# A change to a kernel

A Trainium2 kernel in raw Bass. Each change is traced through the code before it is run; then its result is given, and at the end why.

## The inputs

From the reference program:

~~~python
kernel_name = 'mk_xattn_ffn_d1_seqx_r4_e6dd6f'
~~~

The reference program's inputs, by name, type and shape:

~~~text
x: float32 [32, 128, 512]
ctx_2048: float32 [32, 128, 512]
mask_Bx1xSxS_fk0: float32 [32, 1, 128, 128]
L0_xattn_Wq: float32 [512, 512]
L0_xattn_Wk: float32 [512, 512]
L0_xattn_Wv: float32 [512, 512]
L0_xattn_Wo: float32 [512, 512]
L0_xattn_gate: float32 [1, 32, 1, 1]
L0_ffn_router_w: float32 [8, 512]
L0_ffn_w1: float32 [8, 704, 512]
L0_ffn_w2: float32 [8, 512, 352]
~~~

## The kernel

This version passes the check below. Parts that the changes do not touch are left out, as marked.

~~~python
from contextlib import ExitStack
import numpy as np
import concourse.bass as bass
from concourse import mybir
F32, F32R, F16 = mybir.dt.float32, mybir.dt.float32r, mybir.dt.float16
BF16, I32, U32 = mybir.dt.bfloat16, mybir.dt.int32, mybir.dt.uint32
ALU, ACT, AX = mybir.AluOpType, mybir.ActivationFunctionType, mybir.AxisListType
P = 128
NB = 32
T = NB * P
D = 512
NC_ = D // P
NH = 32
HD = D // NH
NE = 8
F = 352
FCH = [(0, 128), (128, 128), (256, 96)]
WS = 64.0
YS = 16.0
EPS = 1e-5
PAIRS = NH // 2
GROUPS = NH // 4
VW = HD + 1
VC = 32
LB = 4
SLOTS = 2 * T // P + NE - 1
TAB = 16
TERMS = ((0, 0), (0, 1), (1, 0))
STACK_AT = (7, 8, 9, 10, 11, 12, 13, 15)
class Batch:
    def __init__(self, it, off, unroll=2):
        self.it, self.off, self.unroll = it, off, unroll
        self.n = unroll * it + off
        self.par = off % 2
    def shift(self, d):
        return Batch(self.it, self.off + d, self.unroll)
    def use(self, buffers):
        return self.unroll // buffers * self.it + self.off // buffers
class Event:
    def __init__(self, sem, per=1):
        self.sem, self.per = sem, per
    def at(self, batch, k=None):
        value = self.per * batch.n + (self.per if k is None else k)
        return max(value, 0) if isinstance(value, int) else value
class ListRows:
    def __init__(self, sem):
        self.sem = sem
    def at(self, batch):
        return 32 * batch.n + 16 * NE
class Loaded:
    def __init__(self, sems):
        self.sems = sems
    def sem(self, batch):
        return self.sems[batch.off % len(self.sems)]
    def at(self, batch):
        value = 16 * batch.use(len(self.sems)) + 16
        return max(value, 0) if isinstance(value, int) else value
def attention_phase(nc, ctx, dram, keep):
    def sb(name, shape, dt):
        return ctx.enter_context(nc.sbuf_tensor(name, shape, dt))
    def ps(name, shape, dt):
        return ctx.enter_context(nc.psum_tensor(name, shape, dt))
    def ev(name, per=1):
        return Event(keep["semaphores"].enter_context(nc.semaphore(name)), per)
    def ld(name, n):
        return Loaded([keep["semaphores"].enter_context(nc.semaphore(f"{name}{k}")) for k in range(n)])
# ... lines 67 to 69 left out
    iot, slot, tiles, ends, ex, begin, valid, at, exi, ati = keep["slots"]
# ... lines 71 to 90 left out
    t1 = sb("t1", [P, D], F32)
    t2 = sb("t2", [P, D], F32)
    t3 = sb("t3", [P, D], F32)
    identf = t3[:, 0:P]
    qs = sb("qs", [P, NH, 4, HD], F16)
    ks = sb("ks", [P, NH, 4, HD], F16)
# ... lines 97 to 140 left out
    def half(bank):
        return bank[:, :].bitcast(F16).rearrange("p (a n) -> p a n", a=8)
# ... lines 143 to 157 left out
    q_t1, q_t2, q_r, q_hi, q_lo = (ev(n) for n in ("q_t1", "q_t2", "q_r", "q_hi", "q_lo"))
    k_t1, k_t2, k_r, k_hi, k_lo = (ev(n) for n in ("k_t1", "k_t2", "k_r", "k_hi", "k_lo"))
# ... lines 160 to 174 left out
    r_gap, r_ex, r_weigh = ev("r_gap"), ev("r_ex"), ev("r_weigh", 3)
    r_sel, r_wsel, r_row = (ev(n) for n in ("r_sel", "r_wsel", "r_row"))
    f_p, f_c, f_pos, f_cnt, f_step = ev("f_p"), ev("f_c"), ev("f_pos"), ev("f_cnt"), ev("f_step", 4)
    block = ctx.enter_context(nc.Block())
    A0 = Batch(0, 0)
    def whole(n):
        return isinstance(n.n, int) and n.n == 0
    def walk(eng, step, first, last):
        def near(b, lacks):
            step(b, *(None if d in lacks else b.shift(d) for d in (-2, -1, 1, 2)))
        first(Batch(0, 0))
        near(Batch(0, 0), (-2, -1))
        near(Batch(0, 1), (-2,))
        near(Batch(0, 2), ())
        near(Batch(0, 3), ())
        with eng.Fori(0, NB // 2 - 3) as it:
            near(Batch(it, 4), ())
            near(Batch(it, 5), ())
        near(Batch(0, NB - 2), (2,))
        near(Batch(0, NB - 1), (1, 2))
        last(Batch(0, NB - 1))
    def heads(t):
        return t[:, :].rearrange("p (h d) -> p h d", d=HD)
    def twice(t):
        return heads(t).unsqueeze(2).to_broadcast([P, NH, 2, HD])
    def slice_of(n, part):
        return w1s[:, bass.ds(n.n, 1), part, :].rearrange("p a n -> p (a n)")
    def m_bank():
        return md[0][:, :].bitcast(BF16)[:, 0:2 * P].rearrange(
            "p (a n) -> p a n", a=2)
    @block.sync
    def _(sp):
        def load_x(n):
            source = dram["x"](n)
            sp.wait_ge(x_n.sem, x_n.at(n.shift(-2)))
            sp.dma_start(xin[:, n.par, :], source).then_inc(x_in.sem(n), 16)
        def load_residual(n):
            source = dram["x"](n)
            sp.wait_ge(x_2.sem, x_2.at(n.shift(-2)))
            sp.dma_start(xres[:, n.par, :], source).then_inc(xr_in.sem(n), 16)
# ... lines 215 to 248 left out
        def step(b, c, d, n, m):
            if m:
                load_x(m)
            if n:
                load_c(n)
                load_m(n)
            load_residual(b)
            if d:
                store(d)
            if n:
                load_w(n)
        def last(n):
            for used in (v_p, av_p):
                sp.wait_ge(used.sem, used.at(n))
            for e in range(len(keep["w2f"])):
                sp.dma_start(keep["w2f"][e][:, 0:2, :], dram["w2a"][e]).then_inc(keep["w2_in"][e], 16)
                sp.dma_start(keep["w2f"][e][0:96, 2, :], dram["w2b"][e]).then_inc(keep["w2_in"][e], 16)
            store(n)
        walk(sp, step, lambda b: None, last)
        sp.wait_ge(out_st.sem(Batch(0, NB - 1)), out_st.at(Batch(0, NB - 1)))
        sp.wait_ge(h2_st.sem(Batch(0, NB - 1)), h2_st.at(Batch(0, NB - 1)))
    @block.gpsimd
    def _(pool):
# ... lines 272 to 292 left out
        const(pool.iota(posi[:, 0:1], pattern=[[1, 1]], base=0, channel_multiplier=1))
        const(pool.tensor_copy(tok[:, 0:1], posi[:, 0:1]))
        const(pool.tensor_scalar(tok[:, 1:2], tok[:, 0:1], -1.0, float(P - 1), ALU.mult, ALU.add))
        const(pool.tensor_scalar(ebase[:, :], iota8[:, :], float(T), None, ALU.mult))
        const(pool.memset(count[:, :], 0.0))
        padding = on[:, :].bitcast(I32).rearrange("p (t q n) -> p t q n", t=2, n=2)
        pool.memset(on[:, :], 0.0).then_inc(pad_c.sem, 1)
        pool.wait_ge(pad_c.sem, 1)
        pool.iota(padding[:, :, :, 0], pattern=[[0, 2], [1, P]], base=0, channel_multiplier=0).then_inc(pad_on.sem, 1)
        def stage_a(n):
            pool.wait_ge(x_ve.sem, x_ve.at(n))
            pool.tensor_tensor(mv[:, 0, 3:4], mv[:, 0, 2:3], mhalf[:, :], ALU.pow).then_inc(x_rs.sem, 1)
        def x_low(n):
            pool.wait_ge(x_hi.sem, x_hi.at(n))
            pool.tensor_tensor(xcs[:, 1, :], nat[:, :], xcs[:, 0, :], ALU.subtract).then_inc(x_lo.sem, 1)
        def rotate(n, t, e1, e2, er, eh, el, high, rest):
            pool.wait_ge(e1.sem, e1.at(n))
            pool.wait_ge(e2.sem, e2.at(n))
            pool.tensor_tensor(t[:, :], t[:, :], t2[:, :], ALU.add).then_inc(er.sem, 1)
            pool.wait_ge(eh.sem, eh.at(n))
            pool.wait_ge(er.sem, er.at(n))
            pool.tensor_tensor(rest, twice(t), high, ALU.subtract).then_inc(el.sem, 1)
        def step(b, c, d, n, m):
            if m:
                stage_a(m)
            if n:
                rotate(n, t1, q_t1, q_t2, q_r, q_hi, q_lo, qs[:, :, 0:2, :], qs[:, :, 2:4, :])
                rotate(n, t3, k_t1, k_t2, k_r, k_hi, k_lo, ks[:, :, 0:4:2, :], ks[:, :, 1:4:2, :])
            if d:
                norm_h(d)
            w_slice(b)
            if m:
                x_low(m)
            if c:
                enter_lists(c)
        def w_slice(n):
            pool.wait_ge(w_hi.sem, w_hi.at(n))
            pool.tensor_tensor(slice_of(n, 1), wst[:, :], slice_of(n, 0),
                               ALU.subtract).then_inc(w_lo.sem, 1)
        def norm_h(n):
            pool.wait_ge(h_ve.sem, h_ve.at(n))
            pool.tensor_tensor(mv[:, 1, 3:4], mv[:, 1, 2:3], mhalf[:, :], ALU.pow).then_inc(h_rs.sem, 1)
        def enter_lists(n):
            pool.wait_ge(f_pos.sem, f_pos.at(n))
            pool.wait_ge(r_row.sem, r_row.at(n))
            pool.wait_ge(list_held.sem, list_held.at(n.shift(-1)))
            pool.tensor_tensor(held[:, 1:2], held[:, 2:3], held[:, 2:3], ALU.add).then_inc(list_held.sem, 1)
            if whole(n):
                pool.wait_ge(list_pad.sem(n), list_pad.at(n))
            for e in range(NE if whole(n) else 2):
                pool.indirect_dma_start(
                    out=dram["lists"], out_offset=bass.IndirectOffsetOnAxis(ap=posi[:, e:e + 1], axis=0),
                    in_=row[:, e, :], in_offset=None).then_inc(list_st.sem, 16)
        def first(n):
            stage_a(n)
            rotate(n, t1, q_t1, q_t2, q_r, q_hi, q_lo, qs[:, :, 0:2, :], qs[:, :, 2:4, :])
            rotate(n, t3, k_t1, k_t2, k_r, k_hi, k_lo, ks[:, :, 0:4:2, :], ks[:, :, 1:4:2, :])
            stage_a(n.shift(1))
            x_low(n.shift(1))
        def last(n):
            pool.wait_ge(w_lo.sem, w_lo.at(n))
            pool.iota(iot, pattern=[[1, SLOTS]], base=0, channel_multiplier=0).then_inc(iot_d.sem, 1)
            norm_h(n)
            enter_lists(n.shift(-1))
            enter_lists(n)
        walk(pool, step, first, last)
        pool.wait_ge(list_st.sem, list_st.at(Batch(0, NB - 1)))
    @block.scalar
    def _(act):
        def x_high(n):
            act.wait_ge(x_n.sem, x_n.at(n))
            act.wait_ge(x_tp.sem, x_tp.at(n.shift(-1)))
            act.activation(xcs[:, 0, :], nat[:, :], ACT.Copy).then_inc(x_hi.sem, 1)
# ... lines 366 to 378 left out
        def x_turned(n):
            act.wait_ge(x_tp.sem, x_tp.at(n))
            act.wait_ge(v_p.sem, v_p.at(n.shift(-1)))
            act.activation(xT[:, :, :, :].rearrange("p a c n -> p (a c) n"), half(ma[0]),
                           ACT.Copy).then_inc(x_T.sem, 1)
        def ak_high(n):
            act.wait_ge(ak_p.sem, ak_p.at(n))
            act.wait_ge(stk_t.sem, stk_t.at(n.shift(-1)))
            act.activation(aks[:, :, 0:4:2, :], twice(ma[1]), ACT.Copy, scale=1 / WS).then_inc(ak_hi.sem, 1)
        def adapter_values(n):
            act.wait_ge(av_p.sem, av_p.at(n))
            act.wait_ge(av_pe.sem, av_pe.at(n.shift(-2)))
            act.activation(vv[:, n.par, 1, :, 0:HD], heads(ma[1]), ACT.Copy, scale=1 / WS).then_inc(av_v.sem, 1)
        def mask_hi(n):
            act.wait_ge(m_in.sem(n), m_in.at(n))
            act.wait_ge(t_pe.sem, t_pe.at(n.shift(-2)))
            act.activation(mskp[:, n.par, 0, :], msk[:, n.par, :], ACT.Copy).then_inc(m_hi.sem, 1)
        def q_high(n):
            act.wait_ge(q_r.sem, q_r.at(n))
            act.wait_ge(stk_t.sem, stk_t.at(n.shift(-1)))
            act.activation(qs[:, :, 0:2, :], twice(t1), ACT.Copy).then_inc(q_hi.sem, 1)
        def k_high(n):
            act.wait_ge(k_r.sem, k_r.at(n))
            act.wait_ge(stk_t.sem, stk_t.at(n.shift(-1)))
            act.activation(ks[:, :, 0:4:2, :], twice(t3), ACT.Copy).then_inc(k_hi.sem, 1)
        def own_values(n):
            act.wait_ge(v_p.sem, v_p.at(n))
            act.wait_ge(av_pe.sem, av_pe.at(n.shift(-2)))
            act.activation(vv[:, n.par, 0, :, 0:HD], heads(ma[0]), ACT.Copy, scale=1 / WS).then_inc(v_v.sem, 1)
        def stack_out(n, g):
            act.wait_ge(t_pe.sem, t_pe.at(n.shift(-1), 2 * g + 2))
            act.wait_ge(stk_t.sem, stk_t.at(n, g + 1))
            bank, pairs = half(ma[g % 2]), slice(2 * g, 2 * g + 2)
            for j in range(2):
                r = slice(64 * j, 64 * j + 64)
                act.activation(qz[r, pairs, j, :], bank[r, 0:2], ACT.Copy)
            keys = bank[:, 2:6].rearrange("p (k a) n -> p k a n", k=2)
            act.activation(kk[:, :, pairs, :], keys, ACT.Copy).then_inc(stk_o.sem, 1)
        def exps(n, u):
            path = u % 2
            act.wait_ge(t_pe.sem, t_pe.at(n, u + 1))
            act.wait_ge(av_pe.sem, av_pe.at(n, u - 1))
            act.activation(pr[:, path, :, :], st[path][:, :, :], ACT.Exp).then_inc(p_ex.sem, 1)
        def values_T(n, o):
            act.wait_ge(av_pe.sem, av_pe.at(n, 4 * o + 4))
            act.wait_ge(v_back.sem, v_back.at(n, o))
            act.activation(avT[:, :, :], av[o % 2][:, :, :], ACT.Copy).then_inc(v_T.sem, 1)
        def w_slice(n):
            act.wait_ge(w_in.sem(n), w_in.at(n))
            act.activation(slice_of(n, 0), wst[:, :], ACT.Copy, scale=WS)
            act.activation(wst[:, :], wst[:, :], ACT.Copy, scale=WS).then_inc(w_hi.sem, 1)
        def out_hi(n):
            act.wait_ge(n_o.sem, n_o.at(n))
            act.wait_ge(h_tp.sem, h_tp.at(n.shift(-1)))
            act.wait_ge(h2_st.sem(n.shift(-1)), h2_st.at(n.shift(-1)))
            act.activation(ohs[:, 0, :], on[:, :], ACT.Copy).then_inc(o_hi.sem, 1)
        def out_T(n):
            act.wait_ge(o_tp.sem, o_tp.at(n))
            act.wait_ge(o_p.sem, o_p.at(n.shift(-1)))
            act.activation(oT[:, :, :, :].rearrange("p a c n -> p (a c) n"), half(md[0]),
                           ACT.Copy).then_inc(o_T.sem, 1)
        def h_high(n):
            act.wait_ge(h_n.sem, h_n.at(n))
            act.wait_ge(o_tp.sem, o_tp.at(n))
            act.activation(ohs[:, 0, :], nat[:, :], ACT.Copy).then_inc(h_hi.sem, 1)
        def h_transposed(n):
            act.wait_ge(h_tp.sem, h_tp.at(n))
            act.wait_ge(r_p.sem, r_p.at(n.shift(-1)))
            act.activation(hT[:, :, :, :].rearrange("p a c n -> p (a c) n"), half(md[0]), ACT.Copy).then_inc(h_T.sem, 1)
        def router_exp(n):
            act.wait_ge(r_gap.sem, r_gap.at(n))
            act.activation(gap[:, 1:2], gap[:, 0:1], ACT.Exp, scale=1 / WS).then_inc(r_ex.sem, 1)
        def step(b, c, d, n, m):
            if n:
                ctx_hi(n)
                mask_hi(n)
            if d:
                out_hi(d)
            for u in range(2 * GROUPS):
                exps(b, u)
                if u == 0 and d:
                    out_T(d)
                if u == 2:
                    if n:
                        q_high(n)
                    if c:
                        router_exp(c)
                    w_slice(b)
                if u == 3 and n:
                    k_high(n)
                if u == 4 and n:
                    ak_high(n)
                if u >= 5 and u % 4 == 1:
                    values_T(b, u // 4 - 1)
                if u == 5 and d:
                    h_high(d)
                if u == 6 and d:
                    h_transposed(d)
                if u == 9 and m:
                    x_high(m)
                if n and u in STACK_AT:
                    stack_out(n, STACK_AT.index(u))
            values_T(b, 3)
            if n:
                own_values(n)
                adapter_values(n)
            if m:
                x_turned(m)
        def first(n):
            mask_hi(n)
            x_turned(n)
            ctx_hi(n)
            q_high(n)
            k_high(n)
            ak_high(n)
            x_high(n.shift(1))
            for g in range(GROUPS):
                stack_out(n, g)
            own_values(n)
            adapter_values(n)
            x_turned(n.shift(1))
        def last(n):
            router_exp(n.shift(-1))
            out_hi(n)
            out_T(n)
            h_high(n)
            h_transposed(n)
            router_exp(n)
        walk(act, step, first, last)
    @block.vector
    def _(dve):
        def ctx_lo(n):
            dve.wait_ge(c_hi.sem, c_hi.at(n))
            dve.tensor_tensor(cT[:, 1, :, :].rearrange("p c n -> p (c n)"), cin[:, :],
                              cT[:, 0, :, :].rearrange("p c n -> p (c n)"), ALU.subtract).then_inc(c_lo.sem, 1)
        def mask_lo(n):
            dve.wait_ge(m_hi.sem, m_hi.at(n))
            dve.tensor_tensor(mskp[:, n.par, 1, :], msk[:, n.par, :], mskp[:, n.par, 0, :].bitcast(F32),
                              ALU.subtract).then_inc(m_lo.sem, 1)
        def x_low(n):
            dve.wait_ge(x_hi.sem, x_hi.at(n))
            dve.tensor_tensor(xcs[:, 1, :], nat[:, :], xcs[:, 0, :], ALU.subtract).then_inc(x_lo.sem, 1)
        def stats_x(n):
            dve.wait_ge(x_in.sem(n), x_in.at(n))
            dve.bn_stats(stat[:, 0, 0:6], xin[:, n.par, :]).then_inc(x_part.sem, 1)
            dve.wait_ge(x_part.sem, x_part.at(n, 1))
            dve.memset(held[:, 0:1], 0.0)
            dve.bn_aggr(mv[:, 0, 0:2], stat[:, 0, 0:6]).then_inc(x_part.sem, 1)
            dve.wait_ge(x_part.sem, x_part.at(n, 2))
            dve.tensor_scalar(mv[:, 0, 2:3], mv[:, 0, 1:2], EPS, None, ALU.add).then_inc(x_ve.sem, 1)
        def norm_x(n):
            dve.wait_ge(x_rs.sem, x_rs.at(n))
            dve.wait_ge(h_hi.sem, h_hi.at(n.shift(-3)))
            dve.wait_ge(h_lo.sem, h_lo.at(n.shift(-3)))
            dve.tensor_scalar(nat[:, :], xin[:, n.par, :], mv[:, 0, 0:1], mv[:, 0, 3:4], ALU.subtract,
                              ALU.mult).then_inc(x_n.sem, 1)
# ... lines 535 to 541 left out
        for k, n in enumerate((0, 1, 2, 3)):
# ... lines 543 to 549 left out
            dve.scalar_tensor_tensor(out=wts[n][:, :, 1, :], in0=keep["stage"](n), scalar=WS,
                                     in1=wts[n][:, :, 0, :], op0=ALU.mult, op1=ALU.subtract).then_inc(wt_lo.sem, 1)
        dve.wait_ge(act_c.sem, 2)
        dve.scalar_tensor_tensor(out=rw[:, :, 1, :], in0=rwf[:, :, :], scalar=WS, in1=rw[:, :, 0, :],
                                 op0=ALU.mult, op1=ALU.subtract).then_inc(dve_c.sem, 1)
        dve.wait_ge(const_in.sem(A0), const_in.at(A0.shift(2)))
        def ak_low(n):
            dve.wait_ge(ak_hi.sem, ak_hi.at(n))
            for j in range(2):
                i = dve.scalar_tensor_tensor(out=aks[:, :, 2 * j + 1, :], in0=heads(ma[1]), scalar=1 / WS,
                                             in1=aks[:, :, 0, :], op0=ALU.mult, op1=ALU.subtract)
            i.then_inc(ak_lo.sem, 1)
        def rotate(n, tab, bank, t, proj, e1, e2, free):
            dve.wait_ge(proj.sem, proj.at(n))
            free()
            cos = rope[:, tab, :].unsqueeze(1).to_broadcast([P, NH, HD])
            dve.tensor_tensor(heads(t), heads(bank), cos, ALU.mult).then_inc(e1.sem, 1)
            for j in range(2):
                a, z = slice(8 * j, 8 * j + 8), slice(8 - 8 * j, 16 - 8 * j)
                sin = rope[:, tab + 1, a].unsqueeze(1).to_broadcast([P, NH, HD // 2])
                i = dve.tensor_tensor(heads(t2)[:, :, a], heads(bank)[:, :, z], sin, ALU.mult)
            i.then_inc(e2.sem, 1)
        def rotate_q(n):
            def free():
                dve.wait_ge(q_lo.sem, q_lo.at(n.shift(-1)))
                dve.wait_ge(q_hi.sem, q_hi.at(n.shift(-1)))
                dve.wait_ge(k_r.sem, k_r.at(n.shift(-1)))
            rotate(n, 0, ma[0], t1, q_p, q_t1, q_t2, free)
        def rotate_k(n):
            def free():
                dve.wait_ge(k_lo.sem, k_lo.at(n.shift(-1)))
                dve.wait_ge(k_hi.sem, k_hi.at(n.shift(-1)))
                dve.wait_ge(q_r.sem, q_r.at(n))
            rotate(n, 2, ma[1], t3, k_p, k_t1, k_t2, free)
# ... lines 584 to 611 left out
        def normal(n, o):
            bank = av[o % 2][:, :, :].rearrange("p (a g) (j c) -> p a (g j) c", a=2, c=VC)
            dve.wait_ge(v_back.sem, v_back.at(n, o + 1))
            dve.reciprocal(rc[:, :, :], bank[:, :, :, HD]).then_inc(n_rc.sem, 1)
            dve.wait_ge(n_rc.sem, n_rc.at(n, o + 1))
            dve.tensor_tensor(rc[:, 1, :], rc[:, 1, :], tg[:, 8 * o:8 * o + 8], ALU.mult).then_inc(n_rg.sem, 1)
            dve.wait_ge(n_rg.sem, n_rg.at(n, o + 1))
            dve.tensor_tensor(part2[:, :, :, :], bank[:, :, :, 0:HD],
                              rc[:, :, :].unsqueeze(3).to_broadcast([P, 2, 8, HD]), ALU.mult).then_inc(n_o2.sem, 1)
            dve.wait_ge(n_o2.sem, n_o2.at(n, o + 1))
            if o == 0:
                if whole(n):
                    dve.wait_ge(list_pad.sem(n), list_pad.at(n))
                dve.wait_ge(o_hi.sem, o_hi.at(n.shift(-1)))
                dve.wait_ge(o_lo.sem, o_lo.at(n.shift(-1)))
            dve.tensor_tensor(heads(on)[:, 8 * o:8 * o + 8, :], part2[:, 0, :, :], part2[:, 1, :, :],
                              ALU.add).then_inc(n_o.sem, 1)
        def out_low(n):
            dve.wait_ge(o_hi.sem, o_hi.at(n))
            dve.tensor_tensor(ohs[:, 1, :], on[:, :], ohs[:, 0, :], ALU.subtract).then_inc(o_lo.sem, 1)
        def residual(n):
# ... lines 633 to 642 left out
            dve.wait_ge(h_part.sem, h_part.at(n, 2))
            dve.tensor_scalar(mv[:, 1, 2:3], mv[:, 1, 1:2], EPS, None, ALU.add).then_inc(h_ve.sem, 1)
        def norm_h(n, x_batch):
            dve.wait_ge(h_rs.sem, h_rs.at(n))
            if x_batch:
                dve.wait_ge(x_hi.sem, x_hi.at(x_batch))
                dve.wait_ge(x_lo.sem, x_lo.at(x_batch))
            dve.tensor_scalar(nat[:, :], x2[:, :], mv[:, 1, 0:1], mv[:, 1, 3:4], ALU.subtract,
                              ALU.mult).then_inc(h_n.sem, 1)
        def h_low(n):
            dve.wait_ge(h_hi.sem, h_hi.at(n))
            dve.tensor_tensor(ohs[:, 1, :], nat[:, :], ohs[:, 0, :], ALU.subtract).then_inc(h_lo.sem, 1)
        def router_logits(n):
            dve.wait_ge(r_p.sem, r_p.at(n))
            dve.tensor_copy(lg[:, :], md[1][:, 0:NE]).then_inc(r_lg.sem, 1)
        def router_top(n):
            dve.wait_ge(r_lg.sem, r_lg.at(n))
            dve.memset(held[:, 0:1], 0.0)
            dve.max(top[:, :], lg[:, :]).then_inc(r_pick.sem, 1)
            dve.wait_ge(r_pick.sem, r_pick.at(n, 1))
            dve.tensor_tensor(gap[:, 0:1], top[:, 1:2], top[:, 0:1], ALU.subtract).then_inc(r_gap.sem, 1)
            for k in range(2):
                dve.tensor_scalar(key[:, k, :], lg[:, :], top[:, k:k + 1], -float(NE), ALU.is_equal,
                                  ALU.mult).then_inc(r_pick.sem, 1)
                dve.wait_ge(r_pick.sem, r_pick.at(n, 2 + 4 * k))
                dve.tensor_tensor(key[:, k, :], key[:, k, :], iota8[:, :], ALU.add).then_inc(r_pick.sem, 1)
                dve.wait_ge(r_pick.sem, r_pick.at(n, 3 + 4 * k))
                if k:
                    dve.scalar_tensor_tensor(out=key[:, k, :], in0=oh[:, 0, :], scalar=2.0 * NE,
                                             in1=key[:, k, :], op0=ALU.mult, op1=ALU.add).then_inc(r_pick.sem, 1)
                    dve.wait_ge(r_pick.sem, r_pick.at(n, 8))
                dve.tensor_reduce(lowest[:, k:k + 1], key[:, k, :], AX.X, ALU.min).then_inc(r_pick.sem, 1)
                dve.wait_ge(r_pick.sem, r_pick.at(n, 4 + 5 * k))
                dve.tensor_scalar(oh[:, k, :], iota8[:, :], -float(NE), lowest[:, k:k + 1], ALU.add,
                                  ALU.is_equal).then_inc(r_pick.sem, 1)
                dve.wait_ge(r_pick.sem, r_pick.at(n, 5 + 5 * k))
            dve.wait_ge(f_p.sem, f_p.at(n.shift(-1)))
            dve.tensor_tensor(sel[:, :], oh[:, 0, :], oh[:, 1, :], ALU.add).then_inc(r_sel.sem, 1)
        def router_counts(n):
            dve.wait_ge(f_p.sem, f_p.at(n))
            dve.tensor_tensor(pos[:, :], ma[0][:, 0:NE], count[:, :], ALU.add).then_inc(f_c.sem, 1)
            dve.wait_ge(f_c.sem, f_c.at(n))
            dve.tensor_tensor(count[:, :], ma[0][:, NE:2 * NE], count[:, :], ALU.add).then_inc(f_cnt.sem, 1)
        def router_weights(n):
            dve.wait_ge(r_ex.sem, r_ex.at(n))
            dve.tensor_scalar(gap[:, 2:3], gap[:, 1:2], 1.0, None, ALU.add).then_inc(r_weigh.sem, 1)
            if whole(n):
                dve.wait_ge(r_weigh.sem, r_weigh.at(n, 1))
                dve.reciprocal(gap[:, 3:4], gap[:, 2:3]).then_inc(r_weigh.sem, 1)
                dve.wait_ge(r_weigh.sem, r_weigh.at(n, 2))
                dve.tensor_tensor(w2nd[:, :], gap[:, 1:2], gap[:, 3:4], ALU.mult).then_inc(r_weigh.sem, 1)
                dve.tensor_scalar(wsel[:, :], oh[:, 0, :], gap[:, 3:4], None, ALU.mult).then_inc(r_wsel.sem, 1)
                dve.tensor_copy(row[:, :, :].bitcast(I32)[:, :, 0], tok[:, 0:1].to_broadcast([P, NE]))
                dve.wait_ge(r_weigh.sem, r_weigh.at(n, 3))
                dve.wait_ge(r_wsel.sem, r_wsel.at(n))
                dve.scalar_tensor_tensor(out=row[:, :, 1], in0=oh[:, 1, :], scalar=w2nd[:, :], in1=wsel[:, :],
                                         op0=ALU.mult, op1=ALU.add).then_inc(r_row.sem, 1)
            else:
                dve.wait_ge(list_st.sem, list_st.at(n.shift(-1)))
                dve.tensor_copy(row[:, 0:2, :].bitcast(I32)[:, :, 0],
                                tok[:, 0:1].to_broadcast([P, 2])).then_inc(r_weigh.sem, 1)
                dve.wait_ge(r_weigh.sem, r_weigh.at(n, 2))
                dve.reciprocal(row[:, 0, 1:2], gap[:, 2:3]).then_inc(r_weigh.sem, 1)
                dve.wait_ge(r_weigh.sem, r_weigh.at(n, 3))
                dve.tensor_tensor(row[:, 1, 1:2], gap[:, 1:2], row[:, 0, 1:2], ALU.mult).then_inc(r_row.sem, 1)
        def router_rows(n):
            if whole(n):
                dve.tensor_scalar(unsel[:, :], sel[:, :], -1.0, 1.0, ALU.mult, ALU.add).then_inc(f_step.sem, 1)
                dve.wait_ge(f_step.sem, f_step.at(n, 1))
                dve.scalar_tensor_tensor(out=pos[:, :], in0=unsel[:, :], scalar=tok[:, 1:2], in1=pos[:, :],
                                         op0=ALU.mult, op1=ALU.add).then_inc(f_step.sem, 1)
                dve.wait_ge(f_step.sem, f_step.at(n, 2))
                dve.tensor_tensor(pos[:, :], pos[:, :], ebase[:, :], ALU.add).then_inc(f_step.sem, 1)
                dve.wait_ge(f_step.sem, f_step.at(n, 3))
                dve.tensor_copy(posi[:, :], pos[:, :]).then_inc(f_pos.sem, 1)
            else:
                dve.tensor_tensor(pos[:, :], pos[:, :], ebase[:, :], ALU.add).then_inc(f_step.sem, 1)
                dve.wait_ge(f_step.sem, f_step.at(n, 1))
                dve.tensor_tensor(chosen[:, :, :], oh[:, :, :], pos[:, :].unsqueeze(1).to_broadcast([P, 2, NE]),
                                  ALU.mult).then_inc(f_step.sem, 1)
                dve.wait_ge(f_step.sem, f_step.at(n, 2))
                dve.tensor_reduce(place[:, :], chosen[:, :, :], AX.X, ALU.add).then_inc(f_step.sem, 1)
                dve.wait_ge(f_step.sem, f_step.at(n, 3))
                dve.tensor_copy(posi[:, 0:2], place[:, :]).then_inc(f_pos.sem, 1)
            dve.tensor_scalar(tok[:, 0:1], tok[:, 0:1], float(P), None, ALU.add).then_inc(f_step.sem, 1)
            dve.wait_ge(f_step.sem, f_step.at(n, 4))
        def step(b, c, d, n, m):
            if m:
                stats_x(m)
            if n:
                ctx_lo(n)
                mask_lo(n)
            if d:
                out_low(d)
            if c:
                router_top(c)
            if n:
                rotate_q(n)
                rotate_k(n)
            if c:
                router_weights(c)
            if d:
                residual(d)
            if c:
                router_counts(c)
                router_rows(c)
            if d:
                norm_h(d, n)
                h_low(d)
            if n:
                ak_low(n)
            if m:
                norm_x(m)
            normal(b, 0)
            if d:
                router_logits(d)
            if n:
                maxima(n, 0)
                maxima(n, 1)
            normal(b, 1)
            if n:
                for g in range(2, 6):
                    maxima(n, g)
            normal(b, 2)
            if n:
                for g in range(6, GROUPS):
                    maxima(n, g)
                neg_max(n, b)
            else:
                normal(b, 3)
        def first(n):
            rotate_q(n)
            ctx_lo(n)
            rotate_k(n)
            ak_low(n)
            stats_x(n.shift(1))
            norm_x(n.shift(1))
            for g in range(GROUPS):
                maxima(n, g)
            neg_max(n)
        def last(n):
            router_top(n.shift(-1))
            out_low(n)
            router_counts(n.shift(-1))
            router_weights(n.shift(-1))
            router_rows(n.shift(-1))
            residual(n)
            norm_h(n, None)
            h_low(n)
            router_logits(n)
            router_top(n)
            router_counts(n)
            router_weights(n)
            router_rows(n)
            experts_slots()
        def experts_slots():
# ... lines 799 to 802 left out
            made = [0]
            dve.wait_ge(iot_d.sem, iot_d.at(Batch(0, 0)))
            def table(ins):
                ins.then_inc(tab.sem, 1)
# ... lines 807 to 831 left out
    def _(pe):
# ... lines 833 to 842 left out
        def wait_weight(k):
            pe.wait_ge(wt_lo.sem, k)
        def x_turn(n):
            pe.wait_ge(x_hi.sem, x_hi.at(n))
            pe.wait_ge(x_lo.sem, x_lo.at(n))
            pe.wait_ge(v_v.sem, v_v.at(n.shift(-1)))
            transposes(ma[0], xcs).then_inc(x_tp.sem, 1)
        def q(n):
            pe.wait_ge(x_T.sem, x_T.at(n))
            project(ma[0], xT, wq).then_inc(q_p.sem, 1)
        def k(n):
            pe.wait_ge(av_v.sem, av_v.at(n.shift(-1)))
            project(ma[1], xT, wk).then_inc(k_p.sem, 1)
        def ak(n):
            pe.wait_ge(c_hi.sem, c_hi.at(n))
            pe.wait_ge(c_lo.sem, c_lo.at(n))
            pe.wait_ge(k_t1.sem, k_t1.at(n))
            pe.wait_ge(k_t2.sem, k_t2.at(n))
            project(ma[1], cT, wk).then_inc(ak_p.sem, 1)
        def v(n):
            pe.wait_ge(stk_o.sem, stk_o.at(n, GROUPS - 1))
            project(ma[0], xT, wv).then_inc(v_p.sem, 1)
        def avp(n):
            pe.wait_ge(stk_o.sem, stk_o.at(n))
            project(ma[1], cT, wv).then_inc(av_p.sem, 1)
# ... lines 868 to 872 left out
        def stack(n, g):
            if g == 0:
                pe.wait_ge(q_lo.sem, q_lo.at(n))
                pe.wait_ge(k_lo.sem, k_lo.at(n))
                pe.wait_ge(ak_lo.sem, ak_lo.at(n))
                pe.wait_ge(f_cnt.sem, f_cnt.at(n.shift(-3)))
            if g >= 2:
                pe.wait_ge(stk_o.sem, stk_o.at(n, g - 1))
            turn_pairs(qs, ma[g % 2], 0, 2 * g, 2)
            turn_pairs(ks, ma[g % 2], 2, 2 * g, 2)
            turn_pairs(aks, ma[g % 2], 4, 2 * g, 2).then_inc(stk_t.sem, 1)
        def adapter_scores(n, g):
            pe.wait_ge(stk_o.sem, stk_o.at(n, g + 1))
            pe.wait_ge(s_ad.sem, s_ad.at(n, g))
            if g == 0:
                pe.wait_ge(r_lg.sem, r_lg.at(n.shift(-2)))
            for j in range(4):
                h = 4 * g + j
                i = pe.matmul(sm[1][:, j, :], qz[:, h // 2, h % 2, :], akst[:, h // 2, :], start=True, stop=True)
            i.then_inc(s_pa.sem, 1)
        def own_scores(n, g):
            pe.wait_ge(stk_o.sem, stk_o.at(n, g + 1))
            pe.wait_ge(s_own.sem, s_own.at(n, g))
            for j in range(4):
                h = 4 * g + j
                i = pe.matmul(sm[0][:, j, :], qz[:, h // 2, h % 2, :], kst[:, h // 2, :], start=True, stop=True)
            i.then_inc(s_po.sem, 1)
        def scores(n, g):
            adapter_scores(n, g)
            own_scores(n, g)
        def max_turn(n):
            pe.wait_ge(mp3.sem, mp3.at(n))
            for path in range(2):
                i = pe.transpose(m_bank()[0:3 * NH, path, :], mp[:, path, :, :].rearrange("p a h -> p (a h)"),
                                 ident_bf[:, :])
            i.then_inc(mp_t.sem, 1)
        def scores_T(n, u):
            g, path = u // 2, u % 2
            if u == 0:
                pe.wait_ge(m_T.sem, m_T.at(n))
                pe.wait_ge(m_lo.sem, m_lo.at(n))
                pe.wait_ge(m_hi.sem, m_hi.at(n))
            if u >= 2:
                pe.wait_ge(p_ex.sem, p_ex.at(n, u - 1))
            bank, keys = st[path], (kst, akst)[path]
            for j in range(2):
                p = 2 * g + j
                pe.matmul(bank[:, 2 * j:2 * j + 2, :], keys[:, p, :], qz[:, p, :, :], start=(j == 0), stop=False,
                          skip_group_check=True)
            if path == 0:
                for part in range(2):
                    pe.matmul(bank[:, :, :], mskp[:, n.par, part, :],
                              identr[:, :].unsqueeze(1).to_broadcast([P, 4, P]), start=False, stop=False,
                              skip_group_check=True)
            for j in range(4):
                h = 4 * g + j
                i = pe.matmul(bank[:, j, :], hsel[:, h:h + 1].to_broadcast([3 * NH, P]), mT[:, path, :],
                              start=False, stop=(j == 3), skip_group_check=True)
            i.then_inc(t_pe.sem, 1)
        def values(n, u):
            g, path = u // 2, u % 2
            pe.wait_ge(p_ex.sem, p_ex.at(n, u + 1))
            if u == 0:
                pe.wait_ge(av_v.sem, av_v.at(n))
                pe.wait_ge(v_v.sem, v_v.at(n))
            if u % 4 == 0:
                pe.wait_ge(n_o.sem, n_o.at(n, u // 4 - 1))
            for j in range(4):
                h = 4 * g + j
                i = pe.matmul(av[u // 4 % 2][VC * j:VC * j + VW, 2 * path + g % 2, :], vv[:, n.par, path, h, :],
                              pr[:, path, j, :], start=True, stop=True)
            i.then_inc(av_pe.sem, 1)
        def values_back(n, o):
            pe.wait_ge(v_T.sem, v_T.at(n, o + 1))
            for k in range(4):
                i = pe.transpose(av[o % 2][:, k, :], avT[:, k, :], identr[:, :].bitcast(F32))
            i.then_inc(v_back.sem, 1)
        def out_turn(n):
            pe.wait_ge(o_hi.sem, o_hi.at(n))
            pe.wait_ge(o_lo.sem, o_lo.at(n))
            transposes(md[0], ohs).then_inc(o_tp.sem, 1)
        def out_project(n):
            pe.wait_ge(o_T.sem, o_T.at(n))
            project(md[1], oT, wo).then_inc(o_p.sem, 1)
        def h_turn(n):
            pe.wait_ge(h_lo.sem, h_lo.at(n))
            pe.wait_ge(h_hi.sem, h_hi.at(n))
            transposes(md[0], ohs).then_inc(h_tp.sem, 1)
        def router(n):
            pe.wait_ge(h_T.sem, h_T.at(n))
            project(md[1], hT, rw, NE).then_inc(r_p.sem, 1)
        def places(n, query_batch=None):
            pe.wait_ge(r_sel.sem, r_sel.at(n))
            pe.wait_ge(f_cnt.sem, f_cnt.at(n.shift(-1)))
            if query_batch:
                pe.wait_ge(q_t1.sem, q_t1.at(query_batch))
                pe.wait_ge(q_t2.sem, q_t2.at(query_batch))
            pe.matmul(ma[0][:, 0:NE], tri[:, :], sel[:, :], start=True, stop=True)
            pe.matmul(ma[0][:, NE:2 * NE], ones[:, :], sel[:, :], start=True, stop=True).then_inc(f_p.sem, 1)
        def step(b, c, d, n, m):
            if n:
                q(n)
            for u in range(2 * GROUPS):
                scores_T(b, u)
                if u >= 6 and u % 4 == 2:
                    values_back(b, u // 4 - 1)
                if u == 0 and d:
                    out_turn(d)
                if u == 2 and n:
                    k(n)
                if u == 3 and d:
                    out_project(d)
                if u == 4 and n:
                    ak(n)
                if u == 6 and d:
                    h_turn(d)
                if u == 7 and d:
                    router(d)
                if n and u in STACK_AT:
                    stack(n, STACK_AT.index(u))
                if n and u - 1 in STACK_AT:
                    adapter_scores(n, STACK_AT.index(u - 1))
                if u:
                    values(b, u - 1)
                if u == 3 and c:
                    places(c, n)
                if n and u - 1 in STACK_AT:
                    own_scores(n, STACK_AT.index(u - 1))
            if n:
                adapter_scores(n, GROUPS - 1)
            values(b, 2 * GROUPS - 1)
            if n:
                own_scores(n, GROUPS - 1)
                v(n)
                avp(n)
            values_back(b, 3)
            if m:
                x_turn(m)
            if n:
                max_turn(n)
        def first(n):
            pe.wait_ge(dve_c.sem, 1)
            x_turn(n)
            wait_weight(1)
            q(n)
            wait_weight(2)
            k(n)
            ak(n)
            stack(n, 0)
            for g in range(GROUPS):
                if g + 1 < GROUPS:
                    stack(n, g + 1)
                scores(n, g)
            wait_weight(4)
            pe.wait_ge(dve_c.sem, 4)
            v(n)
            avp(n)
            x_turn(n.shift(1))
            max_turn(n)
        def last(n):
            places(n.shift(-1))
            out_turn(n)
            out_project(n)
            h_turn(n)
            router(n)
            places(n)
        walk(pe, step, first, last)
def expert_phase(nc, ctx, dram, keep):
    def sb(name, shape, dt):
        return ctx.enter_context(nc.sbuf_tensor(name, shape, dt))
    def ps(name, shape, dt):
        return ctx.enter_context(nc.psum_tensor(name, shape, dt))
    def sem(name):
        return keep["semaphores"].enter_context(nc.semaphore(name))
    def ev(name, per=1):
        return Event(sem(name), per)
    w1s, count, ident16, held = keep["w1s"], keep["count"], keep["ident16"], keep["held"]
    tab = keep["tab"]
    iot, slot, tiles, ends, ex, begin, valid, at, exi, ati = keep["slots"]
    KF = len(FCH)
# ... lines 1053 to 1066 left out
    py = ps("py", [P, 8, P], F16)
# ... lines 1068 to 1078 left out
    block = ctx.enter_context(nc.Block())
    def number(eng, table, n, top):
        return eng.value_load(table[0:1, bass.ds(n.n, 1)], min_val=0, max_val=top)
    def walk(eng, step):
        head = (SLOTS - 1) % LB + LB
        for k in range(head):
# ... lines 1085 to 1090 left out
    def _(sp):
        def load_w2(e):
            sp.dma_start(w2f[e % LB][:, 0:2, :], dram["w2a"][e]).then_inc(w2_in[e % LB], 16)
            sp.dma_start(w2f[e % LB][0:96, 2, :], dram["w2b"][e]).then_inc(w2_in[e % LB], 16)
        def load_last_w2():
            for e in range(LB, NE):
                sp.wait_ge(w2_hi.sem, w2_hi.at(Batch(0, 0), 2 * (e - LB) + 2))
                sp.wait_ge(w2_lo.sem, w2_lo.at(Batch(0, 0), 2 * (e - LB) + 2))
                load_w2(e)
        load_w2(LB - 1)
        sp.wait_ge(tab.sem, tab.at(Batch(0, 0), TAB))
        def step(s, is_first, is_last):
            place = number(sp, ati, s, NE * (T // P) - 1)
            source = dram["list_tiles"][bass.ds(place, 1), :, :].rearrange("a p n -> (a p) n")
            sp.wait_ge(w_row.sem, w_row.at(s.shift(-LB)))
            sp.wait_ge(g_in.sem(s), g_in.at(s.shift(-LB)))
            sp.dma_start(lrow[:, s.off % LB, :], source).then_inc(l_in.sem(s), 16)
            if isinstance(s.n, int) and s.n == 2:
                load_last_w2()
# ... lines 1110 to 1131 left out
        def step(s, is_first, is_last):
            gather(s)
            if s.off >= 3:
                add_rows(s.shift(-3))
            if is_last:
                for k in (-2, -1, 0):
                    add_rows(s.shift(k))
# ... lines 1139 to 1154 left out
        def step(s, is_first, is_last):
            act.wait_ge(gate_p.sem, gate_p.at(s))
            act.wait_ge(y_a.sem, y_a.at(s.shift(-1)))
            act.activation(sg[:, :], y1[s.par][0][:, 0:F], ACT.Silu, scale=1 / WS).then_inc(g_silu.sem, 1)
            if not is_last:
                rows_turned(s.shift(1))
            act.wait_ge(y_a.sem, y_a.at(s))
            act.wait_ge(y_tp.sem, y_tp.at(s.shift(-1)))
            act.activation(yp[:, 0, :], ya[:, :], ACT.Copy).then_inc(y_hi.sem, 1)
            if not is_first:
                expert_out(s.shift(-1))
            if is_last:
                expert_out(s)
# ... lines 1168 to 1182 left out
        def step(s, is_first, is_last):
            dve.wait_ge(l_in.sem(s), l_in.at(s))
            dve.wait_ge(y_st.sem(s), y_st.at(s.shift(-LB)))
            dve.tensor_copy(dst[:, s.off % LB:s.off % LB + 1], lrow[:, s.off % LB, 0:1].bitcast(I32))
            dve.wait_ge(y_o.sem, y_o.at(s.shift(-2)))
            dve.scalar_tensor_tensor(out=wrow[:, s.par:s.par + 1], in0=lrow[:, s.off % LB, 1:2],
                                     scalar=1 / (WS * YS), in1=valid[:, bass.ds(s.n, 1)],
                                     op0=ALU.mult, op1=ALU.mult).then_inc(w_row.sem, 1)
            dve.wait_ge(g_silu.sem, g_silu.at(s))
            dve.wait_ge(up_p.sem, up_p.at(s))
            dve.wait_ge(y_lo.sem, y_lo.at(s.shift(-1)))
            dve.wait_ge(y_hi.sem, y_hi.at(s.shift(-1)))
            dve.scalar_tensor_tensor(out=ya[:, :], in0=y1[s.par][1][:, 0:F], scalar=YS / WS, in1=sg[:, :],
                                     op0=ALU.mult, op1=ALU.mult).then_inc(y_a.sem, 1)
            dve.wait_ge(y_hi.sem, y_hi.at(s))
            dve.tensor_tensor(yp[:, 1, :], ya[:, :], yp[:, 0, :], ALU.subtract).then_inc(y_lo.sem, 1)
            dve.wait_ge(y_tp.sem, y_tp.at(s))
            dve.wait_ge(y_p.sem, y_p.at(s.shift(-1)))
            for part in range(2):
                dve.tensor_copy(yT[:, part, 0:2, :], py[:, KF * part:KF * part + 2, :])
                i = dve.tensor_copy(yT[0:96, part, 2, :], py[0:96, KF * part + 2, :])
            i.then_inc(y_T.sem, 1)
# ... lines 1205 to 1242 left out
        def step(s, is_first, is_last):
            d = s.shift(-1)
            if is_first:
                turn_rows(s)
            e = number(pe, exi, s, NE - 1)
            inner(s, 0, e)
            if not is_first:
                turn_inner(d)
            inner(s, 1, e)
            if not is_last:
                turn_rows(s.shift(1))
            if is_first:
                pe.wait_ge(w2_lo.sem, w2_lo.at(Batch(0, 0), 2 * NE))
                pe.wait_ge(w2_hi.sem, w2_hi.at(Batch(0, 0), 2 * NE))
            else:
                outer(d, number(pe, exi, d, NE - 1))
            if is_last:
                turn_inner(s)
                outer(s, number(pe, exi, s, NE - 1))
        walk(pe, step)
def program(nc, x, ctx, mask, wq, wk, wv, wo, gate, router, w1, w2a, w2b, rope, out):
    def tile(t):
        return lambda n: t[bass.ds(n.n, 1), :, :].rearrange("a p n -> (a p) n")
    h2 = nc.dram_tensor("h2_pairs", [T, 2 * D], F16, kind="Internal").ap()
    lists = nc.dram_tensor("lists", [NE * T, 2], F32, kind="Internal").ap()
    with ExitStack() as both:
        w1s = both.enter_context(nc.sbuf_tensor("w1s", [P, NE * NC_, 2, 2 * F], F16))
        count = both.enter_context(nc.sbuf_tensor("count", [P, NE], F32))
        ident16 = both.enter_context(nc.sbuf_tensor("ident16", [P, P], F16))
        qkv = [both.enter_context(nc.sbuf_tensor(f"w_{n}", [P, NC_, 2, D], F16)) for n in "qkv"]
        w2f = [t[:, :, :, :].rearrange("p c a n -> p (c a n)").bitcast(F32)[:, 0:len(FCH) * D].rearrange(
            "p (c n) -> p c n", n=D) for t in qkv]
        w2_in = [both.enter_context(nc.semaphore(f"w2_in{k}")) for k in range(4)]
        slots, k = [], 0
        wst = both.enter_context(nc.sbuf_tensor("wst", [P, 2 * F], F32))
# ... lines 1278 to 1283 left out
        tab = Event(both.enter_context(nc.semaphore("tab")))
        held = both.enter_context(nc.sbuf_tensor("held", [P, 4], F32))
        def stage(n):
            room = w1s[:, 20:32, :, :].rearrange("p s a n -> p (s a n)").bitcast(F32)
            return room[:, n * NC_ * D:(n + 1) * NC_ * D].rearrange("p (c n) -> p c n", c=NC_)
# ... lines 1289 to 1306 left out
def kernel(x, ctx_2048, mask_Bx1xSxS_fk0, L0_xattn_Wq, L0_xattn_Wk, L0_xattn_Wv, L0_xattn_Wo, L0_xattn_gate,
# ... lines 1308 to 1310 left out
    def chunks(w):
        return np.ascontiguousarray(np.asarray(w).reshape(NC_, P, -1).transpose(1, 0, 2))
# ... lines 1313 to 1325 left out
    args = [nc.dram_tensor(n, a.shape, mybir.dt.from_np(a.dtype), kind="ExternalInput").ap()
            for n, a in arrays.items()]
    out = nc.dram_tensor("out", (NB, P, D), F32, kind="ExternalOutput").ap()
# ... lines 1329 to 1332 left out
~~~

## The check

Each version is built for the chip and then run in the instruction-level simulator with its race detector on. The run must end, and the outputs must be finite and agree with the reference within bounds. A version can fail by a data race, a semaphore race, a deadlock, NaN or inf, wrong values, a read of memory that it has not written, or a refusal by the build. The simulator fills memory that was never written with NaN and refuses most reads of bytes that still belong to an earlier tile.

## Change 1, to the kernel above

~~~diff
--- before.py
+++ after.py
@@ -22,11 +22,13 @@
 GROUPS = NH // 4
 VW = HD + 1
 VC = 32
+LOOP = 8
 LB = 4
 SLOTS = 2 * T // P + NE - 1
 TAB = 16
 TERMS = ((0, 0), (0, 1), (1, 0))
-STACK_AT = (7, 8, 9, 10, 11, 12, 13, 15)
+STACK_AT = (6, 7, 8, 9, 10, 11, 13, 15)
+SCORES_AT = (8, 9, 10, 11, 12, 13, 14)
 class Batch:
     def __init__(self, it, off, unroll=2):
         self.it, self.off, self.unroll = it, off, unroll
@@ -187,9 +189,11 @@
         near(Batch(0, 1), (-2,))
         near(Batch(0, 2), ())
         near(Batch(0, 3), ())
-        with eng.Fori(0, NB // 2 - 3) as it:
-            near(Batch(it, 4), ())
-            near(Batch(it, 5), ())
+        with eng.Fori(0, (NB - 8) // LOOP) as it:
+            for k in range(LOOP):
+                near(Batch(it, 4 + k, LOOP), ())
+        near(Batch(0, NB - 4), ())
+        near(Batch(0, NB - 3), ())
         near(Batch(0, NB - 2), (2,))
         near(Batch(0, NB - 1), (1, 2))
         last(Batch(0, NB - 1))
@@ -305,22 +309,35 @@
         def x_low(n):
             pool.wait_ge(x_hi.sem, x_hi.at(n))
             pool.tensor_tensor(xcs[:, 1, :], nat[:, :], xcs[:, 0, :], ALU.subtract).then_inc(x_lo.sem, 1)
-        def rotate(n, t, e1, e2, er, eh, el, high, rest):
-            pool.wait_ge(e1.sem, e1.at(n))
-            pool.wait_ge(e2.sem, e2.at(n))
-            pool.tensor_tensor(t[:, :], t[:, :], t2[:, :], ALU.add).then_inc(er.sem, 1)
-            pool.wait_ge(eh.sem, eh.at(n))
-            pool.wait_ge(er.sem, er.at(n))
-            pool.tensor_tensor(rest, twice(t), high, ALU.subtract).then_inc(el.sem, 1)
+        def q_sum(n):
+            pool.wait_ge(q_t1.sem, q_t1.at(n))
+            pool.wait_ge(q_t2.sem, q_t2.at(n))
+            pool.tensor_tensor(t1[:, :], t1[:, :], t2[:, :], ALU.add).then_inc(q_r.sem, 1)
+        def q_low(n):
+            pool.wait_ge(q_hi.sem, q_hi.at(n))
+            pool.wait_ge(q_r.sem, q_r.at(n))
+            pool.tensor_tensor(qs[:, :, 2:4, :], twice(t1), qs[:, :, 0:2, :], ALU.subtract).then_inc(q_lo.sem, 1)
+        def k_sum(n):
+            pool.wait_ge(k_t1.sem, k_t1.at(n))
+            pool.wait_ge(k_t2.sem, k_t2.at(n))
+            pool.tensor_tensor(t3[:, :], t3[:, :], t2[:, :], ALU.add).then_inc(k_r.sem, 1)
+        def k_low(n):
+            pool.wait_ge(k_hi.sem, k_hi.at(n))
+            pool.wait_ge(k_r.sem, k_r.at(n))
+            pool.tensor_tensor(ks[:, :, 1:4:2, :], twice(t3), ks[:, :, 0:4:2, :], ALU.subtract).then_inc(k_lo.sem, 1)
         def step(b, c, d, n, m):
+            if n:
+                q_sum(n)
+                q_low(n)
+            w_slice(b)
             if m:
                 stage_a(m)
             if n:
-                rotate(n, t1, q_t1, q_t2, q_r, q_hi, q_lo, qs[:, :, 0:2, :], qs[:, :, 2:4, :])
-                rotate(n, t3, k_t1, k_t2, k_r, k_hi, k_lo, ks[:, :, 0:4:2, :], ks[:, :, 1:4:2, :])
+                k_sum(n)
             if d:
                 norm_h(d)
-            w_slice(b)
+            if n:
+                k_low(n)
             if m:
                 x_low(m)
             if c:
@@ -345,8 +362,10 @@
                     in_=row[:, e, :], in_offset=None).then_inc(list_st.sem, 16)
         def first(n):
             stage_a(n)
-            rotate(n, t1, q_t1, q_t2, q_r, q_hi, q_lo, qs[:, :, 0:2, :], qs[:, :, 2:4, :])
-            rotate(n, t3, k_t1, k_t2, k_r, k_hi, k_lo, ks[:, :, 0:4:2, :], ks[:, :, 1:4:2, :])
+            q_sum(n)
+            q_low(n)
+            k_sum(n)
+            k_low(n)
             stage_a(n.shift(1))
             x_low(n.shift(1))
         def last(n):
@@ -456,34 +475,36 @@
                 out_hi(d)
             for u in range(2 * GROUPS):
                 exps(b, u)
-                if u == 0 and d:
-                    out_T(d)
+                if u == 1 and n:
+                    q_high(n)
                 if u == 2:
-                    if n:
-                        q_high(n)
+                    w_slice(b)
+                    if d:
+                        out_T(d)
+                if u == 3:
                     if c:
                         router_exp(c)
-                    w_slice(b)
-                if u == 3 and n:
-                    k_high(n)
+                    if n:
+                        k_high(n)
                 if u == 4 and n:
                     ak_high(n)
+                if u == 5 and d:
+                    h_high(d)
                 if u >= 5 and u % 4 == 1:
                     values_T(b, u // 4 - 1)
-                if u == 5 and d:
-                    h_high(d)
-                if u == 6 and d:
+                if u == 7 and d:
                     h_transposed(d)
                 if u == 9 and m:
                     x_high(m)
                 if n and u in STACK_AT:
                     stack_out(n, STACK_AT.index(u))
+            if n:
+                own_values(n)
             values_T(b, 3)
-            if n:
-                own_values(n)
-                adapter_values(n)
             if m:
                 x_turned(m)
+            if n:
+                adapter_values(n)
         def first(n):
             mask_hi(n)
             x_turned(n)
@@ -727,17 +748,17 @@
             dve.tensor_scalar(tok[:, 0:1], tok[:, 0:1], float(P), None, ALU.add).then_inc(f_step.sem, 1)
             dve.wait_ge(f_step.sem, f_step.at(n, 4))
         def step(b, c, d, n, m):
+            if n:
+                ctx_lo(n)
+                mask_lo(n)
+                rotate_q(n)
+            if d:
+                out_low(d)
             if m:
                 stats_x(m)
-            if n:
-                ctx_lo(n)
-                mask_lo(n)
-            if d:
-                out_low(d)
             if c:
                 router_top(c)
             if n:
-                rotate_q(n)
                 rotate_k(n)
             if c:
                 router_weights(c)
@@ -748,9 +769,10 @@
                 router_rows(c)
             if d:
                 norm_h(d, n)
+            if n:
+                ak_low(n)
+            if d:
                 h_low(d)
-            if n:
-                ak_low(n)
             if m:
                 norm_x(m)
             normal(b, 0)
@@ -974,40 +996,41 @@
                 q(n)
             for u in range(2 * GROUPS):
                 scores_T(b, u)
-                if u >= 6 and u % 4 == 2:
-                    values_back(b, u // 4 - 1)
-                if u == 0 and d:
-                    out_turn(d)
+                if u in (7, 10, 14):
+                    values_back(b, u // 4 - 1 + u % 2)
                 if u == 2 and n:
                     k(n)
                 if u == 3 and d:
                     out_project(d)
                 if u == 4 and n:
                     ak(n)
-                if u == 6 and d:
+                if u == 7 and d:
                     h_turn(d)
-                if u == 7 and d:
+                if u == 8 and d:
                     router(d)
                 if n and u in STACK_AT:
                     stack(n, STACK_AT.index(u))
-                if n and u - 1 in STACK_AT:
-                    adapter_scores(n, STACK_AT.index(u - 1))
+                if n and u in SCORES_AT:
+                    adapter_scores(n, SCORES_AT.index(u))
                 if u:
                     values(b, u - 1)
+                if u == 2 and d:
+                    out_turn(d)
                 if u == 3 and c:
                     places(c, n)
-                if n and u - 1 in STACK_AT:
-                    own_scores(n, STACK_AT.index(u - 1))
-            if n:
+                if n and u in SCORES_AT:
+                    own_scores(n, SCORES_AT.index(u))
+            if n:
+                v(n)
                 adapter_scores(n, GROUPS - 1)
             values(b, 2 * GROUPS - 1)
             if n:
                 own_scores(n, GROUPS - 1)
-                v(n)
+            if m:
+                x_turn(m)
+            if n:
                 avp(n)
             values_back(b, 3)
-            if m:
-                x_turn(m)
             if n:
                 max_turn(n)
         def first(n):
~~~

### Trace

1. The hunks in diff order.
- Constants: `LOOP = 8` is new, `STACK_AT` becomes (6, 7, 8, 9, 10, 11, 13, 15), and `SCORES_AT` = (8, ..., 14) is new.
- `walk` in the attention phase: a loop of eight batches per trip, then two more peeled batches.
- Pool: `rotate` is split into `q_sum`, `q_low`, `k_sum`, `k_low` (t1, t2, t3, qs, ks; q_r, q_lo, k_r, k_lo). The step is reordered around `w_slice`, `stage_a` and `norm_h`. `first` calls the four parts.
- Scalar: `q_high`, `w_slice`, `out_T`, `router_exp`, `h_high`, `h_transposed`, `own_values`, `adapter_values` move (md[0], ma, qs, wst, vv).
- Vector: `rotate_q`, `out_low`, `stats_x`, `ak_low`, `h_low` move.
- PE: `values_back` gets a new trigger and index (av banks, v_T, v_back). `out_turn`, `h_turn`, `router`, `v`, `avp` and `x_turn` move; the scores in the loop keep their u.

2. Does the new walk cover 32 batches once each? Peeled 0 to 3; the loop runs `(NB - 8) // LOOP` = 24 // 8 = 3 trips, with n = 8*it + 4 + k giving 4..11, 12..19, 20..27; then 28, 29, 30, 31. For four buffers `use` gives 8 // 4 * it + off // 4; n = 12 (it = 1, off = 4) gives 2 + 1 = 3 = 12 // 4. For two buffers, 4 + 2 = 6 = 12 // 2. `shift` passes `self.unroll` on, so neighbours count the same way. Coverage holds.

3. Does the split on Pool lose a wait? `q_sum` keeps q_t1 and q_t2, `q_low` keeps q_hi and q_r, and the k pair keeps the same four. The shared buffer t2 is rewritten by `rotate_k` only after `q_r.at(n)`, and by `rotate_q` only after `k_r.at(n.shift(-1))`. The names q_sum and k_sum use t1/t2 and t3/t2 exactly as the old arguments did. `first` on Pool has the old sequence. No access there is left unordered.

4. Is there a cross-engine cycle through the early part of a step? Take step(0): n = batch 1, m = batch 2, and c and d are None.
- Vector: `ctx_lo(1)`, `mask_lo(1)`, `rotate_q(1)`, `stats_x(2)`, `rotate_k(1)`, `ak_low(1)`, `norm_x(2)`, `normal(0, 0)`.
- Pool: `q_sum(1)`, `q_low(1)`, `w_slice(0)`, `stage_a(2)`, `k_sum(1)`, `k_low(1)`, `x_low(2)`.
- Scalar: `ctx_hi(1)`, `mask_hi(1)`, exps 0, exps 1, `q_high(1)`, exps 2, `w_slice(0)`, exps 3, `k_high(1)`, exps 4, `ak_high(1)`, exps 5, `values_T(0, 0)`.
`q_low` needs `q_high`, which needs `q_r` from `q_sum` and exps 0 and 1 in front of it. Those need t_pe 1, 2 and av_pe at most 0. Pool's `w_slice` needs the scalar one after exps 2 (av_pe 1, from `values(0, 0)` at PE u = 1). `k_sum` then needs `rotate_k`, which needs `k(1)` at PE u = 2 and q_r. This prefix advances.

5. The PE loop of step(0), by hand. `q(1)`; u = 0: scores_T 0. u = 1: scores_T 1, values 0. u = 2: scores_T 2, `k(1)`, values 1. u = 3: scores_T 3, values 2. u = 4: scores_T 4, `ak(1)`, values 3. u = 5: scores_T 5, values 4. u = 6: scores_T 6, `stack(1, 0)`, values 5. The stack waits for q_lo, k_lo and ak_lo, which step 4 supplies; its f_cnt wait is on a negative batch and clamps to zero. At the end of u = 6, av_pe has been given six increments by `values` 0 to 5.

6. Which index does `values_back` receive at u = 7? The line is `if u in (7, 10, 14):` with `values_back(b, u // 4 - 1 + u % 2)`.
- u = 7: 7 // 4 = 1, minus 1 is 0, plus 7 % 2 = 1, so o = 1.
- u = 10: 2 - 1 + 0 = 1.
- u = 14: 3 - 1 + 0 = 2.
- After the loop: o = 3.
The sequence is 1, 1, 2, 3; the old triggers u = 6, 10, 14 gave 0, 1, 2, then 3. Half o = 0 is never turned back.

7. Can the call with o = 1 at u = 7 start? It opens with `pe.wait_ge(v_T.sem, v_T.at(n, o + 1))`. For batch 0, `at` gives `per * 0 + 2` = 2 whatever `per` is. The printed producer of v_T is scalar `values_T`, which adds one per call. `values_T(0, 0)` at scalar u = 5 waits for `av_pe.at(n, 4)`; values 0 to 3 supply it, and `v_back.at(n, 0)` is 0. So v_T reaches 1.

8. Where would the second increment come from? `values_T(0, 1)` sits at scalar u = 9 and waits for `av_pe.at(n, 8)`, hence `values` 0 to 7. `values(b, 6)` is issued by PE later in u = 7, and `values(b, 7)` in u = 8. Both follow the blocked wait on the same PE stream. It also waits for `v_back.at(n, 1)`, whose printed increment is inside `values_back` itself. The PE therefore waits for v_T = 2, which waits for PE instructions behind the wait.

9. Do the other engines offer a way out? Scalar finishes exps 6 and `stack_out(1, 0)` and exps 7 (t_pe 8 from scores_T 7, av_pe 6 available). Then `stack_out(1, 1)` waits for `stk_t.at(1, 2)`, from `stack(1, 1)`, which PE issues after `values_back` at u = 7. Vector sits in `normal(0, 0)` at `v_back.at(n, 1)`, which never rises. Pool and sync raise neither v_T nor v_back in the printed lines. The engines synchronise only through semaphores, as the Trainium skill states in its architecture overview, so no timing frees the chain.

10. Remaining moves, briefly.
- `out_turn` after values 1 and `out_T` after exps 2 keep o_hi, o_lo and o_tp waits.
- `h_turn` at u = 7 and `h_transposed` at scalar u = 7 pair through h_tp.
- `own_values` before `values_T(b, 3)` pairs with `v` ahead of the last values; `x_turn` still waits v_v of its previous batch.
- `SCORES_AT` with seven entries plus the tail `GROUPS - 1` gives groups 0 to 7. Group 0 at u = 8 needs stk_o 1.
These involve d, c or u above 7, so batch 0 does not reach them before the block.

11. Does a race come before the block? In batch 0 up to u = 7, the writes to ma[0] by `q(1)` follow x_T, those to ma[1] by `k(1)` follow av_v of batch 0, and `ak(1)` follows k_t1 and k_t2. `stack_out(1, 0)` rewrites qz pairs 0 and 1 after t_pe 4 of batch 0, so after scores_T 0 to 3 have read them. Nothing unordered is found in that prefix. The bodies left out (project, transposes, maxima) are not needed for the finding. The index at u = 7 is certain on every schedule and met in the first step, so the forecast is a hang with PE stopped on v_T at 1 of 2.

Verdict before the run: it deadlocks (chance of passing: 2 in 100).

### Result

The version deadlocked.

~~~text
DeadlockException: Deadlock detected!
simulate(): machine quiescent with 47 timeline(s) still parked — deadlock:
  core 0 I-1349: parked on SemWait { wait: SyncWait { sync_type: semaphore, id: 164, ant_name: Some("stk_t"), wait_mode: sem_ge_imm, wait_value: Some(10), wait_reg: None }, receive_overhead_ns: 8 }
  core 0 I-4356: parked on SemWait { wait: SyncWait { sync_type: semaphore, id: 180, ant_name: Some("v_back"), wait_mode: sem_ge_imm, wait_value: Some(1), wait_reg: None }, receive_overhead_ns: 7 }
  core 0 I-614: parked on SemWait { wait: SyncWait { sync_type: semaphore, id: 135, ant_name: Some("x_hi"), wait_mode: sem_ge_imm, wait_value: Some(3), wait_reg: None }, receive_overhead_ns: 35 }
  core 0 I-8581: parked on SemWait { wait: SyncWait { sync_type: semaphore, id: 179, ant_name: Some("v_T"), wait_mode: sem_ge_imm, wait_value: Some(2), wait_reg: None }, receive_overhead_ns: 29 }
[cut]
~~~

## Trying a fix

Steps 6 to 9 found this fault: v_T at 2 is PE's `values_back(0, 1)` at u = 7, v_back at 1 is Vector's `normal(0, 0)`, stk_t at 10 is Scalar's `stack_out(1, 1)`, and x_hi at 3 is Pool's `x_low(2)`. The message is cut thereafter.

~~~diff
--- before.py
+++ after.py
@@ -998,5 +998,5 @@
                 scores_T(b, u)
                 if u in (7, 10, 14):
-                    values_back(b, u // 4 - 1 + u % 2)
+                    values_back(b, u // 4 - 1)
                 if u == 2 and n:
                     k(n)
~~~

At u = 7, 10 and 14 the index becomes 0, 1 and 2, with 3 after the loop. Each v_T wait then has its producer ahead: scalar u = 5, 9 and 13 need only `values` 3, 7 and 11. The score blocks and the moved router and tail blocks, recounted, keep their waits and form no cycle. The remaining risk is a second fault hidden behind the hang, in `maxima`, `neg_max`, `residual` or other left-out bodies, or in the eight-batch loop. Chance of passing: 88 in 100.

The patched version passed the check.

The run confirms that the index was the fault and that the reordered schedule ends with correct outputs in the simulator; the version was not run on a chip. The patch cures the fault, adds no wait and gives up no part of the change. The forecast's "need only `values` 3, 7 and 11" is false: `values_T` also waits for `v_back.at(n, o)`, which the previous `values_back` raises for o = 1 and 2. The moved hunks were not tested one by one.

## Why change 1 failed

The deciding rule comes from the code: a wait cannot be met by instructions issued behind it on the same engine. Before the change the triggers 6, 10 and 14 all had `u % 4 == 2`, so `u // 4 - 1` gave o = 0, 1 and 2 in order and each wait had its producer ahead. A chip would hang too, since the same waits stand there and the Trainium skill's page on debugging hangs lists unsatisfiable semaphore waits as a cause (not run).

The trace in hindsight. The verdict was right. Step 6 decided it by evaluating the index at each trigger, and steps 7 to 9 showed that the wait stays one short.

Step 11 is false in that scores_T 0 to 3 read pairs 0 and 1: only scores_T 0 and 1 do. The wait in `stack_out` with g = 0 is for `2 * g + 2` = 2, which covers both, and `exps(0, 6)` ahead of it on Scalar has already waited for t_pe 7. The conclusion of that step still holds.

Step 6 is false in calling o = 0 a "half": `o` runs from 0 to 3, and each value stands for eight of the 32 heads. The index it computes is right.

The patched version's pass settles that the remaining moves complete in the simulator; it settles nothing about the chip.

To carry over. When a call inside an unrolled loop is moved to another trip and its index is computed from the trip number, evaluate the index at every trigger. Check that the sequence visits each index once, and that the waits of each call can be met without any instruction behind it on the same engine.
